# A change to a kernel

A Trainium2 kernel in raw Bass. Each change is traced through the code before it is run; then its result is given, and at the end why.

## The inputs

From the reference program:

~~~python
kernel_name = 'mk_decoder_postln_d1_seqx_r2_4d4750'
~~~

The reference program's inputs, by name, type and shape:

~~~text
x: float32 [16, 256, 512]
ctx_1024: float32 [16, 256, 512]
mask_BxSxS2_ik1: int32 [16, 256, 256]
L0_attn_Wq: float32 [1024, 512]
L0_attn_bq: float32 [1024]
L0_attn_Wk: float32 [1024, 512]
L0_attn_bk: float32 [1024]
L0_attn_Wv: float32 [1024, 512]
L0_attn_bv: float32 [1024]
L0_attn_Wo: float32 [512, 1024]
L0_attn_bo: float32 [512]
L0_xattn_Wv: float32 [512, 64]
L0_xattn_Wk: float32 [512, 64]
L0_xattn_Wq: float32 [512, 64]
L0_xattn_Wo: float32 [64, 512]
L0_xattn_bo: float32 [512]
L0_ffn_gate_weight: float32 [32, 512]
L0_ffn_gate_up_proj: float32 [32, 768, 512]
L0_ffn_down_proj: float32 [32, 512, 384]
~~~

## The kernel

This version passes the check below. Parts that the changes do not touch are left out, as marked.

~~~python
import concourse.bass as bass
from concourse import mybir
from contextlib import ExitStack
import math
F32 = mybir.dt.float32
F16 = mybir.dt.float16
I32 = mybir.dt.int32
ALU = mybir.AluOpType
ACT = mybir.ActivationFunctionType
AX = mybir.AxisListType
P = 128
B, S, D = 16, 256, 512
N = B * S
H, DK = 16, 64
E = H * DK
DC = D // P
EC = E // P
TT = S // P
NX, TOP, CAP, F = 32, 8, 512, 384
FC = F // P
CC = CAP // P
XD = 64
WGU = DC * 2 * F
WDN = FC * D
EPS = 1e-5
LOG_P_SCALE = math.log(4096.0)
SCORE = 1.0 / 8.0
W_SCALE = 256.0
P_SCALE = 4096.0
HV = DK + 1
PT = 4
PARTS = ((0, 0), (0, 1), (1, 0))
# ... lines 33 to 36 left out
def count(b, per, c=0):
    return b * per + c
def past(eng, sem, value):
    if isinstance(value, int) and value <= 0:
        return
    eng.wait_ge(sem, value)
def wait_apart(eng, sem, value, held, times):
    if not isinstance(value, int):
        value = eng.snap(eng.to_reg(value))
    eng.wait_ge(held, times)
    past(eng, sem, value)
def waits_apart(eng, held, times, *waits):
    waits = [(sem, value if isinstance(value, int) else eng.snap(eng.to_reg(value))) for sem, value in waits]
    for sem, value in waits:
        eng.wait_ge(held, times)
        past(eng, sem, value)
def build(nc, xT, x_rows, ctxT, mask, wqT, wkT, wvT, woT, bq, bk, bv, bo,
          x_wv, x_wk, x_wq, x_wo, x_bo, gateT, wguT, wdnT, out):
    ctx = ExitStack()
    with ctx:
        def sb(name, shape, dt=F32):
            return ctx.enter_context(nc.sbuf_tensor(name, shape, dt))
        def sem(name):
            return ctx.enter_context(nc.semaphore(name))
        x2_rows = nc.dram_tensor("x2_rows", [N, D + NX], F32, kind="Internal").ap()
        acc_rows = nc.dram_tensor("acc_rows", [N + CAP, D], F32, kind="Internal").ap()
        XQ, XK, XV = slice(0, XD), slice(XD, 3 * XD), slice(3 * XD, 4 * XD)
        XG = slice(4 * XD, 4 * XD + NX)
        arena_wo = sb("arena_wo", [P, 3 * 2 * DC * E + 2 * EC * D], F16)
        arena_w = arena_wo[:, 0:3 * 2 * DC * E]
# ... lines 67 to 71 left out
        stage = sb("stage", [P, 2, WGU + WDN])
# ... lines 73 to 76 left out
        before = sb("before", [P, P], F16)
# ... lines 78 to 85 left out
        neg_half = sb("neg_half", [P, 4])
# ... lines 87 to 91 left out
        arena_v = sb("arena_v", [P, 2 * TT * H * HV], F16)
        v = arena_v[:, :].rearrange("p (s t h d) -> p s t h d", s=2, t=TT, h=H)
        arena_p = sb("arena_p", [P, 2 * CC * (D + NX)])
        probs = arena_p[:, 0:2048].rearrange("p (b h q k) -> p b h q k", b=2, h=2, q=TT)
        halves = arena_p[:, 2048:4096].bitcast(F16).rearrange("p (b h s n) -> p b h s n", b=2, h=2, s=2)
        pT = stage[:, 0, 0:4096].bitcast(F16).rearrange("p (b h m n) -> p b h m n", b=PT, h=2, m=8)
        o_rows = stage[:, 0, 4096:4608].bitcast(F16).rearrange("p (j s t n) -> p j s t n", j=2, s=2, t=TT)
# ... lines 99 to 105 left out
        arena_r = sb("arena_r", [P, 4, TT, D])
        xr, z, x1, x2 = (arena_r[:, k] for k in range(4))
# ... lines 108 to 117 left out
        ct32 = stage[:, 1, 0:1024].rearrange("p (c n) -> p c n", c=DC)
        ct = sb("ct", [P, 2, DC, S], F16)
        mask_i = sb("mask_i", [P, TT, S], I32)
        mask_add = stage[:, 1, 4096:4608].rearrange("p (t n) -> p t n", t=TT)
        x1T = sb("x1T", [P, 2, DC, S], F16)
# ... lines 123 to 132 left out
        x2T = stage[:, 1, 1024:2048].bitcast(F16).rearrange("p (t m n) -> p t m n", t=TT, m=2 * DC)
# ... lines 134 to 149 left out
        hots = stage[:, 1, 2048:4096].bitcast(F16)
# ... lines 151 to 153 left out
        ends = z[:, :, :].rearrange("p t n -> p (t n)")[:, 0:4 * NX * CC].rearrange("p (k e c) -> p k e c", k=4, e=NX)
        slot_code, tok, tok0, empty = ends[:, 0], ends[:, 1], ends[:, 2], ends[:, 3]
        idx_from = sb("idx_from", [P, NX, CC], I32)
        idx_to = sb("idx_to", [P, NX, CC], I32)
        cur_from = sb("cur_from", [P, 2, CC], I32)
        cur_to = sb("cur_to", [P, 2, CC], I32)
# ... lines 160 to 170 stand in the diff
        ew_dn = ew[:, :, :, WGU:NW].rearrange("p b s (c n) -> p b s c n", c=FC)
        hT = arena_w[:, 4 * NW:4 * NW + 2 * FC * CAP].rearrange("p (s f n) -> p s f n", s=2, f=FC)
        y = arena_o[:, :].bitcast(F32).rearrange("p (b c n) -> p b c n", b=2, c=CC)
        xg = arena_p[:, :].rearrange("p (b c n) -> p b c n", b=2, c=CC)
        xg_parts = arena_p[:, :].bitcast(F16).rearrange("p (b c n) -> p b c n", b=2, c=CC)[:, :, :, 0:2 * D]
# ... lines 176 to 182 stand in the diff
        ps_s = (bank[2:4], bank[4:6])
        ps_o = bank[6][:, 0:4 * HV].rearrange("p (g d) -> p g d", g=4)
        ps_x = bank[7]
        ps_gate = bank[7][:, 0:TT * NX].rearrange("p (t e) -> p t e", t=TT)
        ps_pos = bank[7][:, 0:TT * NX]
        ps_slot = bank[7][0:LOW, :].rearrange("p (e h) -> p e h", e=NX)
        ps_h = (bank[0:2], bank[2:4])
        ps_y = bank[4:8]
# ... lines 191 to 195 left out
        s_const = sem("s_const")
# ... lines 197 to 231 left out
        from_done, cur_done = sem("from_done"), sem("cur_done")
        ld_xg = [sem("ld_xg0"), sem("ld_xg1")]
        xg_turned = [sem("xg_turned0"), sem("xg_turned1")]
        ew_hi, ew_lo_gu, ew_lo_dn = sem("ew_hi"), sem("ew_lo_gu"), sem("ew_lo_dn")
        g_mm, u_mm, silu_done = sem("g_mm"), sem("u_mm"), sem("silu_done")
        h_f32, h_hi, h_lo = sem("h_f32"), sem("h_hi"), sem("h_lo")
# ... lines 238 to 247 stand in the diff
        N_CONST, N_CONSTV = 12, 7
        Q0, K0, V0, Q1, K1, V1, Q2, K2, O0, O1, X3, XO = range(12)
        SETUP = 12
        EH, EQ = E // 2, E // 4
        PIECES = {Q0: (0, 0, EQ), Q1: (0, EQ, EQ), Q2: (0, EH, EH), K0: (1, 0, EQ), K1: (1, EQ, EQ), K2: (1, EH, EH),
                  V0: (2, 0, EH), V1: (2, EH, EH)}
        def piece_place(n):
            if n in (O0, O1):
                return arena_r[:, (2, 0)[n - O0]:(4, 2)[n - O0]].rearrange("p k t n -> p (k t) n")
            if n == X3:
                return stage[:, 1, 2048:2048 + DC * (4 * XD + NX)].rearrange("p (c n) -> p c n", c=DC)
            at = stage[:, :, :].rearrange("p k n -> p (k n)")[:, n % 4 * DC * EH:(n % 4 + 1) * DC * EH]
            if n == XO:
                return at[:, 0:D].unsqueeze(1)
# ... lines 262 to 287 left out
        def cols(r):
            return bass.ds(r * S, S)
        def rows_of(ap, b):
            return ap[bass.ds(b * S, S), :].rearrange("(t p) n -> p t n", p=P)
        block = ctx.enter_context(nc.Block())
        @block.sync
        def _(sp):
            def piece(n, src):
                for dst, one in src:
                    sp.dma_start(dst, one).then_inc(piece_sem(n), 16)
# ... lines 298 to 318 left out
            sp.wait_ge(s_const, N_CONST)
# ... lines 320 to 494 left out
            sp.wait_ge(ew_lo_gu, 1)
            sp.wait_ge(ew_lo_dn, 1)
            load_expert(1, 0)
            def turn_tokens(e, k, landed):
                used = count(e, FC, -FC)
                if not isinstance(e, int):
                    used, landed = sp.snap(sp.to_reg(used)), sp.snap(sp.to_reg(landed))
                sp.wait_ge(s_const, N_CONST)
                past(sp, u_mm, used)
                sp.wait_ge(s_const, N_CONST)
                sp.wait_ge(ld_xg[k], landed)
                for c in range(CC):
                    sp.dma_start_transpose(xgT[k][:, :, c * P:(c + 1) * P], xg_parts[:, k, c, :]).then_inc(xg_turned[k], 16)
# ... lines 508 to 511 left out
            def next_but_one(e, place):
                sp.wait_ge(ew_lo_gu, count(e, 1, 1))
                sp.wait_ge(ew_lo_dn, count(e, 1, 1))
                load_expert(e + 2, place)
            with sp.Fori(1, NX // 2 - 1) as m:
                next_but_one(m * 2 - 1, 0)
                turn_tokens(m * 2, 0, count(m, 64, 64))
                next_but_one(m * 2, 1)
                turn_tokens(m * 2 + 1, 1, count(m, 64, 64))
# ... lines 521 to 538 stand in the diff
                for n, (a, c) in enumerate(PARTS):
                    for i in range(chunks):
                        mm = pe.matmul(out_ap, lhs(a, i), rhs(c, i),
                                       start=(n == 0 and i == 0), stop=(n == 2 and i == chunks - 1))
                return mm
            def half_mm(bank, lhs, rhs, chunks):
                per = chunks // 2
                for n, (a, c) in enumerate(PARTS):
                    for i in range(per):
                        for h in range(2):
                            mm = pe.matmul(bank[h * XD:(h + 1) * XD, 0:S], lhs(a, h * per + i), rhs(c, h * per + i),
                                           start=(n == 0 and i == 0), stop=(n == 2 and i == per - 1),
                                           skip_group_check=True)
                return mm
            def qk_pair(b, j):
                if j == 0:
                    pe.wait_ge(xt_lo, count(b, 1, 1))
                if isinstance(b, int) and b == 0 and j == 0:
                    pe.wait_ge(w_split_lo, K0 + 1)
                if isinstance(b, int) and b == 0 and j in (EC // 4, EC // 2):
                    pe.wait_ge(w_split_lo, (K1 if j == EC // 4 else K2) + 1)
                past(pe, qk_hi, count(b, EC, j))
                for w in range(2):
                    mm = split_mm(ps_qk[:, w * S:(w + 1) * S],
                                  lambda a, i: wqkv[:, w, a, i, j * P:(j + 1) * P],
                                  lambda c, i: xt[:, c, i, :], DC)
                mm.then_inc(qk_mm, 1)
            def scores(b, j):
                past(pe, e_done, count(b, 2 * EC, 2 * j - 2))
                pe.wait_ge(qk_lo, count(b, EC, j + 1))
                pe.wait_ge(s_const, N_CONST)
                for n, (a, c) in enumerate(PARTS):
                    for t in range(TT):
                        for h in range(2):
                            hp = slice(h * DK, (h + 1) * DK)
                            mm = pe.matmul(ps_s[j % 2][h][:, t * S:(t + 1) * S],
# ... lines 575 to 577 left out
                mm.then_inc(s_mm, 1)
            def values(b, g, route):
                half, t = g // 2, g % 2
                if isinstance(b, int) and b == 0 and t == 0:
# ... lines 582 to 589 left out
            def weigh(b, j):
                past(pe, o_done, count(b, EC, j))
                if j in (0, EC // 2):
                    pe.wait_ge(v_lo, count(b, 4, 2 if j == 0 else 4))
                    pe.wait_ge(s_const, N_CONST)
                pe.wait_ge(p_turned[j % PT], count(b, 2 * 32, 32 * (j // PT + 1)))
                for t in range(TT):
                    for h in range(2):
                        for n, (a, c) in enumerate(((0, 0), (1, 0), (0, 1))):
                            for i in range(2):
                                mm = pe.matmul(ps_o[:, 2 * t + h, :], pT[:, j % PT, h, 4 * c + 2 * t + i, :],
                                               v[:, a, i, 2 * j + h, :], start=(n == 0 and i == 0), stop=(n == 2 and i == 1))
                mm.then_inc(pv_mm, 1)
# ... lines 603 to 618 left out
            def turn_x1(b, t, fill):
# ... lines 620 to 626 left out
                for c in range(DC):
                    mm = pe.transpose(x1_bank[t][:, c * P:(c + 1) * P], x1[:, t, c * P:(c + 1) * P], ident[:, :])
                mm.then_inc(x1t_mm, 1)
            def ctx_kv(b):
# ... lines 631 to 636 left out
                for t in range(TT):
                    mm = split_mm(ps_v[:, S + t * XD:S + (t + 1) * XD],
# ... lines 639 to 645 left out
            def cross_scores(b):
# ... lines 647 to 649 left out
                for t in range(TT):
                    mm = split_mm(ps_x[:, t * S:(t + 1) * S], lambda a, i: q2[:, a, t * P:(t + 1) * P],
                                  lambda c, i: k2[:, c, :], 1)
                mm.then_inc(s2_mm, 1)
            def cross_turn(b):
                pe.wait_ge(p2_done, count(b, 1, 1))
                for c in range(2):
                    for t in range(TT):
                        mm = pe.transpose(ps_x[:, c * S + t * P:c * S + (t + 1) * P],
# ... lines 659 to 671 left out
            def gate(b, fill):
# ... lines 673 to 675 left out
                for t in range(TT):
                    mm = split_mm(ps_gate[:, t, :], lambda a, i: x2T[:, t, a * DC + i, :],
                                  lambda c, i: wx[:, c, i, XG], DC)
                mm.then_inc(gate_mm, 1)
            def positions(b, route):
# ... lines 681 to 683 left out
                for t in range(TT):
                    pe.matmul(ps_pos[:, t * NX:(t + 1) * NX], before[:, :], sel[:, t, :], start=True, stop=False)
                    mm = pe.matmul(ps_pos[:, t * NX:(t + 1) * NX], ones[:, :], sel_sum[:, t, :],
                                   start=False, stop=True)
                mm.then_inc(pos_mm, 1)
            def fill_slots(b, route):
# ... lines 690 to 692 left out
                for e in range(NX):
                    for t in range(TT):
                        mm = pe.matmul(ps_slot[:, e, :], hot_low[:, t * NX + e, :], hot_high[:, t * NX + e, :],
# ... lines 696 to 924 left out
            pe.wait_ge(s_const, N_CONST)
# ... lines 926 to 928 left out
            def up_gate(e, k, turned):
                pe.wait_ge(xg_turned[k], turned)
                pe.wait_ge(ew_lo_gu, count(e, 1, 1))
                for f in range(FC):
                    n = FC * k + f
                    past(pe, h_f32, count(e, FC, f - 1))
                    split_mm(ps_h[n % 2][0][:, :], lambda a, i: ew_gu[:, k, a, i, f * P:(f + 1) * P],
                             lambda c, i: xgT[k][:, c * DC + i, :], DC).then_inc(g_mm, 1)
                    split_mm(ps_h[n % 2][1][:, :], lambda a, i: ew_gu[:, k, a, i, F + f * P:F + (f + 1) * P],
                             lambda c, i: xgT[k][:, c * DC + i, :], DC).then_inc(u_mm, 1)
            def down(e, k):
                pe.wait_ge(ew_lo_dn, count(e, 1, 1))
                past(pe, y_done, count(e, CC))
                for f in range(FC):
                    pe.wait_ge(h_lo, count(e, FC, f + 1))
                    for c in range(CC):
                        for n, (a, w) in enumerate(PARTS):
                            mm = pe.matmul(ps_y[c][:, :], hT[:, a, f, c * P:(c + 1) * P], ew_dn[:, k, w, f, :],
                                           start=(f == 0 and n == 0), stop=(f == FC - 1 and n == 2))
                        if f == FC - 1:
                            mm.then_inc(y_mm, 1)
# ... lines 950 to 965 stand in the diff
            with pe.Fori(1, NX // 2 - 1) as m:
# ... lines 967 to 974 stand in the diff
                act.wait_ge(piece_sem(n), piece_loaded(n))
                nc.scalar.activation(piece_split(n, 0), piece_place(n), ACT.Copy, scale=W_SCALE).then_inc(w_split_hi, 1)
            def split_x(b):
                act.wait_ge(ld_x, count(b, 16, 16))
                past(act, qk_mm, count(b, EC))
# ... lines 980 to 985 left out
            def qk_out(b, j):
                past(act, s_mm, count(b, EC, j - 1))
                act.wait_ge(qk_mm, count(b, EC, j + 1))
                for w in range(2):
                    at = slice(w * S, (w + 1) * S)
                    nc.scalar.activation(qk32[:, j % 2, at], ps_qk[:, at], ACT.Identity,
                                         bias=bqkv[:, w, j:j + 1], scale=1.0 / W_SCALE)
                    ins = nc.scalar.activation(qk[:, j % 2, 0, at], ps_qk[:, at], ACT.Identity,
                                               bias=bqkv[:, w, j:j + 1], scale=1.0 / W_SCALE)
                ins.then_inc(qk_hi, 1)
            def exps(b, j):
                past(act, p_lo, count(b, 2 * EC, 2 * j - 2))
                act.wait_ge(s_negd, count(b, EC, j + 1))
                for h in range(2):
                    for t in range(TT):
                        n = 2 * h + t
                        ins = nc.scalar.activation(probs[:, j % 2, h, t, :], ps_s[j % 2][h][:, t * S:(t + 1) * S], ACT.Exp,
                                                   bias=s_neg[:, j % 2, n:n + 1], scale=SCORE)
                    ins.then_inc(e_done, 1)
            def probs_hi(b, j):
                for h in range(2):
                    waits_apart(act, s_const, N_CONST,
# ... lines 1008 to 1011 left out
            def values_hi(b, g):
# ... lines 1013 to 1016 left out
                nc.scalar.activation(v[:, 0, t, half * H // 2:(half + 1) * H // 2, 0:DK],
                                     ps_v[:, :].rearrange("p (h d) -> p h d", d=DK), ACT.Copy,
                                     scale=1.0 / W_SCALE).then_inc(v_hi, 1)
            def split_bv():
                act.wait_ge(ld_bias, 48)
                nc.scalar.activation(bv_parts[:, 0, :], bqkv[:, 2, :], ACT.Copy, scale=W_SCALE).then_inc(bv_hi, 1)
            def x1_hi(b, t):
                act.wait_ge(x1t_mm, count(b, TT, t + 1))
                past(act, q2_mm, count(b, 1))
                nc.scalar.activation(x1T[:, 0, :, t * P:(t + 1) * P],
# ... lines 1027 to 1031 left out
            def kv2_hi(b):
                act.wait_ge(kv_mm, count(b, 1, 1))
                past(act, pv2_mm, count(b, 1))
                nc.scalar.activation(k2[:, 0, :], ps_v[:, 0:S], ACT.Copy, scale=1.0 / W_SCALE).then_inc(kv_hi, 1)
                nc.scalar.activation(v2[:, 0].rearrange("p t n -> p (t n)"), ps_v[:, S:S + TT * XD], ACT.Copy,
                                     scale=1.0 / W_SCALE).then_inc(kv_hi, 1)
            def q2_high(b):
                act.wait_ge(q2_mm, count(b, 1, 1))
                past(act, s2_mm, count(b, 1))
                nc.scalar.activation(q2[:, 0, :], ps_x[:, 0:S], ACT.Copy, scale=1.0 / W_SCALE).then_inc(q2_hi, 1)
# ... lines 1042 to 1047 left out
            def turned2_hi(b):
                act.wait_ge(t2_mm, count(b, 1, 1))
                past(act, pv2_mm, count(b, 1))
                nc.scalar.activation(p2T[:, 0].rearrange("p c n -> p (c n)"), ps_x[:, :], ACT.Copy,
                                     scale=P_SCALE).then_inc(t2_hi, 1)
            def o2_high(b):
                act.wait_ge(pv2_mm, count(b, 1, 1))
                past(act, out2_mm, count(b, TT))
                nc.scalar.activation(o2[:, 0, :], ps_x[:, 0:S], ACT.Copy, scale=1.0 / P_SCALE).then_inc(o2_hi, 1)
            W0 = 32 + 48
            W1 = 48
            GU, DN = slice(0, WGU), slice(WGU, NW)
            def weights_hi(e, k, part, place, loads):
                if part == GU:
                    act.wait_ge(ld_w[place], loads)
                    past(act, y_mm, count(e, CC, -CC))
                nc.scalar.activation(ew[:, k, 0, part], stage[:, place, part], ACT.Copy, scale=W_SCALE).then_inc(ew_hi, 1)
# ... lines 1065 to 1259 left out
            def drain():
# ... lines 1261 to 1277 left out
                weights_hi(0, 0, GU, 0, 32)
                x1_hi(B - 1, 0)
                x1_hi(B - 1, 1)
                q2_high(B - 1)
                weights_hi(0, 0, DN, 0, 32)
                exp2(B - 1)
                turned2_hi(B - 1)
                o2_high(B - 1)
# ... lines 1286 to 1302 stand in the diff
                        act.wait_ge(cur_done, count(e, 2, 2))
# ... lines 1304 to 1322 stand in the diff
            def low(dst, src, hi, scale=1.0):
                return vec.scalar_tensor_tensor(out=dst, in0=src, scalar=scale, in1=hi, op0=ALU.mult, op1=ALU.subtract)
            dve.wait_ge(s_const, N_CONST)
            vec.tensor_copy(before[:, :], before_f32[:, :]).then_inc(s_constv, 1)
            vec.tensor_copy(low_no[:, :], count_i[:, 0:LOW]).then_inc(s_constv, 1)
# ... lines 1328 to 1332 left out
            def piece_lo(n):
                dve.wait_ge(w_split_hi, n + 1)
                low(piece_split(n, 1), piece_place(n), piece_split(n, 0), W_SCALE).then_inc(w_split_lo, 1)
# ... lines 1336 to 1342 left out
            def maxima(b, j):
# ... lines 1344 to 1349 left out
                vec.tensor_scalar(s_neg[:, j % 2, :], s_max[:, j % 2, :], -SCORE, LOG_P_SCALE, ALU.mult, ALU.add).then_inc(s_negd, 1)
            def heads_out(b, j):
# ... lines 1352 to 1355 left out
                vec.tensor_tensor(o32[:, j % 2, :].rearrange("p (g d) -> p g d", g=4), ps_o[:, :, 0:DK],
                                  s_rden[:, j % 2, :].unsqueeze(2).to_broadcast([P, 4, DK]), ALU.mult).then_inc(o_done, 1)
            def values_lo(b, g):
# ... lines 1359 to 1361 left out
                low(v[:, 1, t, hs, 0:DK], ps_v[:, :].rearrange("p (h d) -> p h d", d=DK), v[:, 0, t, hs, 0:DK],
                    1.0 / W_SCALE).then_inc(v_lo, 1)
            def split_bv():
                dve.wait_ge(bv_hi, 1)
                low(bv_parts[:, 1, :], bqkv[:, 2, :], bv_parts[:, 0, :], W_SCALE).then_inc(bv_lo, 1)
            def bias_row():
                dve.wait_ge(bv_mm, 1)
                dve.wait_ge(ld_small, 32)
                vec.scalar_tensor_tensor(out=bo_row[:, :], in0=ps_x[:, :], scalar=1.0 / (W_SCALE * W_SCALE), in1=bo_row[:, :],
                                         op0=ALU.mult, op1=ALU.add).then_inc(bo_done, 1)
            def residual1(b, t):
# ... lines 1373 to 1377 left out
                vec.scalar_tensor_tensor(out=z[:, t, :], in0=ps_v[:, :], scalar=1.0 / W_SCALE, in1=xr[:, t, :],
                                         op0=ALU.mult, op1=ALU.add).then_inc(ln1, 1)
            def moments(b, rows, stats, mv, ve, ln, before_it):
                for t in range(TT):
                    dve.wait_ge(ln, count(b, 7, t + 1))
                    vec.bn_stats(stats[:, t, :], rows[:, t, :]).then_inc(ln, 1)
                for t in range(TT):
                    wait_apart(dve, ln, count(b, 7, TT + t + 1), s_constv, N_CONSTV)
                    vec.bn_aggr(mv[:, t, :], stats[:, t, :]).then_inc(ln, 1)
                past(dve, before_it, count(b, 1))
                dve.wait_ge(ln, count(b, 7, 6))
                vec.tensor_scalar(ve[:, :], mv[:, :, 1], EPS, None, ALU.add).then_inc(ln, 1)
            def norm1(b):
                for t in range(TT):
# ... lines 1392 to 1395 left out
                    vec.scalar_tensor_tensor(out=x1[:, t, :], in0=z[:, t, :], scalar=mv1[:, t, 0:1],
                                             in1=rstd1[:, t:t + 1].to_broadcast([P, D]),
                                             op0=ALU.subtract, op1=ALU.mult).then_inc(x1_done, 1)
            def x1_lo(b, t):
                dve.wait_ge(x1t_hi, count(b, TT, t + 1))
                low(x1T[:, 1, :, t * P:(t + 1) * P], x1_bank[t][:, :].rearrange("p (c n) -> p c n", c=DC),
                    x1T[:, 0, :, t * P:(t + 1) * P]).then_inc(x1t_lo, 1)
# ... lines 1403 to 1405 left out
            def kv2_lo(b):
                dve.wait_ge(kv_hi, count(b, 2, 2))
                low(k2[:, 1, :], ps_v[:, 0:S], k2[:, 0, :], 1.0 / W_SCALE).then_inc(kv_lo, 1)
                low(v2[:, 1].rearrange("p t n -> p (t n)"), ps_v[:, S:S + TT * XD],
                    v2[:, 0].rearrange("p t n -> p (t n)"), 1.0 / W_SCALE).then_inc(kv_lo, 1)
# ... lines 1411 to 1544 left out
            def gate_up_lo(e, k, place):
                weights_lo(e, k, slice(0, WGU), place, 1, ew_lo_gu)
            def down_lo(e, k, place):
                weights_lo(e, k, slice(WGU, NW), place, 2, ew_lo_dn)
# ... lines 1549 to 1730 left out
            def drain():
# ... lines 1732 to 1785 left out
                gate_up_lo(0, 0, 0)
# ... lines 1787 to 1789 left out
                places(B - 1)
                tell_low(B - 1)
                tell_high(B - 1)
                add_slots(B - 1)
                tables(0)
# ... lines 1795 to 1842 stand in the diff
            gp.memset(ident[:, :], 0.0).then_inc(s_const, 1)
            gp.memset(before_f32[:, :], 1.0).then_inc(s_const, 1)
            gp.memset(ones[:, :], 1.0).then_inc(s_const, 1)
            gp.memset(neg_half[:, :], -0.5).then_inc(s_const, 1)
            gp.memset(v[:, 0, :, :, DK], 1.0).then_inc(s_const, 1)
            gp.memset(v[:, 1, :, :, DK], 0.0).then_inc(s_const, 1)
            gp.iota(count_i[:, 0:LOW], [[-1, LOW]], base=0, channel_multiplier=0).then_inc(s_const, 1)
            gp.iota(count_i[:, LOW:LOW + HIGH], [[LOW, HIGH]], base=LOW, channel_multiplier=0).then_inc(s_const, 1)
            gp.iota(count_i[:, LOW + HIGH:LOW + HIGH + TT], [[P, TT]], base=1, channel_multiplier=1).then_inc(s_const, 1)
            gp.iota(spare_i[:, :], [[P, CC]], base=N, channel_multiplier=1).then_inc(s_const, 1)
            pool.wait_ge(s_const, 10)
            gp.affine_select(out=ident[:, :], in_=ident[:, :], compare_op=ALU.not_equal, fill=1.0, base=0,
                             pattern=[[-1, P]], channel_multiplier=1).then_inc(s_const, 1)
            gp.affine_select(out=before_f32[:, :], in_=before_f32[:, :], compare_op=ALU.is_ge, fill=0.0, base=-1,
                             pattern=[[1, P]], channel_multiplier=-1).then_inc(s_const, 1)
            def qk_low(b, j):
                past(pool, s_mm, count(b, EC, j - 1))
                pool.wait_ge(qk_hi, count(b, EC, j + 1))
                gp.tensor_tensor(qk[:, j % 2, 1, :], qk32[:, j % 2, :], qk[:, j % 2, 0, :], ALU.subtract).then_inc(qk_lo, 1)
            def probs_lo(b, j):
                for h in range(2):
                    pool.wait_ge(p_hi, count(b, 2 * EC, 2 * j + h + 1))
                    gp.tensor_tensor(halves[:, j % 2, h, 1, :], probs[:, j % 2, h].rearrange("p t k -> p (t k)"),
                                     halves[:, j % 2, h, 0, :], ALU.subtract).then_inc(p_lo, 1)
            def heads_parts(b, j):
# ... lines 1868 to 1870 left out
                if isinstance(b, int) and b == 0 and g == 0:
                    pool.wait_ge(w_split_hi, Q2 + 1)
                    pool.wait_ge(w_split_lo, Q2 + 1)
                waits_apart(pool, s_const, N_CONST, (o_turned, count(b, EC // 2 * 16, g * 16)), (o_done, count(b, EC, j + 1)))
                rows = o32[:, :, :].rearrange("p j (t n) -> p j t n", t=TT)
                gp.tensor_copy(o_rows[:, :, 0], rows).then_inc(o_hi, 1)
                wait_apart(pool, o_hi, count(b, EC // 2, g + 1), s_const, N_CONST)
                gp.tensor_tensor(o_rows[:, :, 1], rows, o_rows[:, :, 0], ALU.subtract).then_inc(o_lo, 1)
            def add_bias(b):
                if isinstance(b, int) and b == 0:
                    pool.wait_ge(bo_done, 1)
                pool.wait_ge(ld_row, count(b, 16, 16))
                gp.tensor_tensor(xr[:, :, :], xr[:, :, :], bo_row[:, :].unsqueeze(1).to_broadcast([P, TT, D]), ALU.add)\
                  .then_inc(xb_done, 1)
            def mask_rows(b):
                waits_apart(pool, s_const, N_CONST, (s2_dve, count(b, 3, -2)), (ld_mask, count(b, 16, 16)))
                gp.tensor_scalar(mask_add[:, :, :], mask_i[:, :, :], -1.0e9, None, ALU.mult).then_inc(mask_done, 1)
            def rstd(b, ln, dst, ve, done, read):
                pool.wait_ge(ln, count(b, 7, 7))
                past(pool, read, count(b, TT))
                gp.tensor_tensor(dst[:, :], ve[:, :], neg_half[:, 0:TT], ALU.pow).then_inc(done, 1)
            def add_bias2(b):
                pool.wait_ge(x1_done, count(b, TT, TT))
                gp.tensor_tensor(z[:, :, :], x1[:, :, :], xbo_row[:, :].unsqueeze(1).to_broadcast([P, TT, D]), ALU.add)\
                  .then_inc(x1b_done, 1)
            def normalise2(b):
                pool.wait_ge(r2_done, count(b, 1, 1))
                gp.tensor_tensor(p2[:, :, :], p2[:, :, :], rden2[:, :].unsqueeze(2).to_broadcast([P, TT, S]), ALU.mult)\
                  .then_inc(p2_done, 1)
            def zero_spare():
                pool.wait_ge(s_constv, N_CONSTV)
                pool.dma_start(acc_rows[N:N + CAP, :].rearrange("(c p) n -> p c n", p=P),
                               slots[:, :, :].rearrange("p e h -> p (e h)").unsqueeze(1)
                               .to_broadcast([P, CC, D])).then_inc(st_zero, 16)
# ... lines 1905 to 2040 left out
            def column(dst, k, src, e, done):
                gp.tensor_copy(dst[:, k, :], src[:, bass.ds(e, 1), :].rearrange("p a c -> p (a c)")).then_inc(done, 1)
            def column_out(e, k):
                column(cur_to, k, idx_to, e, cur_done)
            def weights_out(e, k):
                past(pool, y_done, count(e, CC, -CC))
                gp.tensor_copy(cur_w[:, k, :], xg[:, k, :, bass.ds(D + e, 1)].rearrange("p c a -> p (c a)")).then_inc(cur_done, 1)
            def gather(e, k):
                column(cur_from, k, idx_from, e, from_done)
                wait_apart(pool, from_done, count(e, 1, 1), s_const, N_CONST)
                for c in range(CC):
                    gp.indirect_dma_start(xg[:, k, c, :], None, x2_rows,
                                          bass.IndirectOffsetOnAxis(ap=cur_from[:, k, c:c + 1], axis=0)).then_inc(ld_xg[k], 16)
            def scatter(e, k):
                for c in range(CC):
                    wait_apart(pool, y_done, count(e, CC, c + 1), s_const, N_CONST)
                    gp.indirect_dma_start(acc_rows, bass.IndirectOffsetOnAxis(ap=cur_to[:, k, c:c + 1], axis=0),
                                          y[:, k, c, :], None, compute_op=ALU.add).then_inc(st_y, 16)
            def expert(e, k, ahead, further, turned):
                pool.wait_ge(s_const, N_CONST)
                pool.wait_ge(xg_turned[k], turned)
                weights_out(e, k)
                if further:
                    wait_apart(pool, cur_done, count(e, 2, 2), s_const, N_CONST)
                    gather(e + 2, k)
                past(pool, st_y, count(e, 64))
# ... lines 2067 to 2072 stand in the diff
            pool.wait_ge(st_w, B * 16)
            pool.wait_ge(st_zero, 16)
            pool.wait_ge(pv_mm, B * EC)
            gather(0, 0)
            gather(1, 1)
            column_out(0, 0)
            pool.wait_ge(table, 2 * TABLE)
            expert(0, 0, True, True, 64)
            expert(1, 1, True, True, 64)
# ... lines 2082 to 2094 stand in the diff
           L0_attn_Wo, L0_attn_bo, L0_xattn_Wv, L0_xattn_Wk, L0_xattn_Wq, L0_xattn_Wo, L0_xattn_bo,
           L0_ffn_gate_weight, L0_ffn_gate_up_proj, L0_ffn_down_proj):
    import numpy as np
    import concourse.bacc as bacc
    from concourse.bass_utils import run_bass_kernel_spmd
    a = np.asarray
    rows = lambda m: a(m).reshape(N, -1)
    cols = lambda m: a(m).reshape(EC, P).T
    given = {
        "xT": rows(x).T, "x_rows": rows(x), "ctxT": rows(ctx_1024).T, "mask": rows(mask_BxSxS2_ik1),
        "wqT": a(L0_attn_Wq).T, "wkT": a(L0_attn_Wk).T, "wvT": a(L0_attn_Wv).T, "woT": a(L0_attn_Wo).T,
        "bq": cols(L0_attn_bq), "bk": cols(L0_attn_bk), "bv": cols(L0_attn_bv), "bo": a(L0_attn_bo),
        "x_wv": a(L0_xattn_Wv), "x_wk": a(L0_xattn_Wk), "x_wq": a(L0_xattn_Wq), "x_wo": a(L0_xattn_Wo),
        "x_bo": a(L0_xattn_bo), "gateT": a(L0_ffn_gate_weight).T,
        "wguT": a(L0_ffn_gate_up_proj).transpose(0, 2, 1), "wdnT": a(L0_ffn_down_proj).transpose(0, 2, 1),
    }
# ... lines 2111 to 2117 stand in the diff
~~~

## The check

Each version is built for the chip and then run in the instruction-level simulator with its race detector on. The run must end, and the outputs must be finite and agree with the reference within bounds. A version can fail by a data race, a semaphore race, a deadlock, NaN or inf, wrong values, a read of memory that it has not written, or a refusal by the build. The simulator fills memory that was never written with NaN and refuses most reads of bytes that still belong to an earlier tile. The race detector takes semaphore waits and drains, with what follows from them, as order. Queue order serves between TensorE's matmuls and transposes, except in the row-tile case below; on another engine it does not order a compute instruction's write after an earlier compute instruction's read, whatever the distance. It also counts as data races, when nothing orders them, two engines on one PSUM bank and 32-partition quadrant, reads included; two matmuls from different row tiles of one tiling mode into one bank and quadrant; and two Pool instructions in which different Q7 cores both read or both write the same 16 partitions, the cores being counted from each operand's start partition. A wait on an engine's compute instruction covers its earlier compute instructions. Most reads of SBUF or PSUM bytes last written under another tensor's name are refused, padding included.

## Change 1, to the kernel above

~~~diff
--- before.py
+++ after.py
@@ -160,11 +160,13 @@
         cur_w = sb("cur_w", [P, 2, CC])
         GT = 4
         GROUPS = N // (GT * P)
-        per3 = xr[:, :, :].rearrange("p t n -> p (t n)")
-        stats3 = per3[:, 0:6 * GROUPS * GT].rearrange("p (g t k) -> p g t k", g=GROUPS, t=GT)
-        mv3 = per3[:, 6 * GROUPS * GT:8 * GROUPS * GT].rearrange("p (g t k) -> p g t k", g=GROUPS, t=GT)
-        ve3, neg_mean3, rstd3, shift3 = (per3[:, k * GROUPS * GT:(k + 1) * GROUPS * GT]
-                                         .rearrange("p (g t) -> p g t", g=GROUPS) for k in range(8, 12))
+        LATE = 2
+        SETS = GROUPS + LATE
+        per3 = x1T[:, :, :, :].rearrange("p s c n -> p (s c n)").bitcast(F32)
+        stats3 = per3[:, 0:6 * SETS * GT].rearrange("p (g t k) -> p g t k", g=SETS, t=GT)
+        mv3 = per3[:, 6 * SETS * GT:8 * SETS * GT].rearrange("p (g t k) -> p g t k", g=SETS, t=GT)
+        ve3, neg_mean3, rstd3, shift3 = (per3[:, k * SETS * GT:(k + 1) * SETS * GT]
+                                         .rearrange("p (g t) -> p g t", g=SETS) for k in range(8, 12))
         NW = WGU + WDN
         ew = arena_w[:, 0:4 * NW].rearrange("p (b s n) -> p b s n", b=2, s=2)
         ew_gu = ew[:, :, :, 0:WGU].rearrange("p b s (c f) -> p b s c f", c=DC)
@@ -176,7 +178,14 @@
         xgT = [a[:, 0:2 * DC * CAP].rearrange("p (m n) -> p m n", m=2 * DC) for a in (arena_v, arena_x)]
         act32 = arena_a[:, :].bitcast(F32).rearrange("p (k b n) -> p k b n", k=2, b=2)
         silu, h32 = act32[:, 0], act32[:, 1]
-        rows3 = arena_wo[:, :].bitcast(F32).rearrange("p (g t n) -> p g t n", g=GROUPS, t=GT)
+        by_rows = lambda ap: ap.rearrange("p (t n) -> p t n", t=GT)
+        WIDE = GT * D
+        rows3 = (by_rows(stage[:, 1, 0:WIDE]), by_rows(stage[:, 1, WIDE:2 * WIDE]),
+                 arena_r[:, 2:4].rearrange("p k t n -> p (k t) n"),
+                 by_rows(stage[:, 0, 0:WIDE]), by_rows(stage[:, 0, WIDE:2 * WIDE]),
+                 by_rows(arena_v[:, 0:2 * WIDE].bitcast(F32)),
+                 by_rows(arena_w[:, 0:2 * WIDE].bitcast(F32)), by_rows(arena_w[:, 2 * WIDE:4 * WIDE].bitcast(F32)))
+        old = (arena_r[:, 0:2].rearrange("p k t n -> p (k t) n"), by_rows(arena_p[:, 0:WIDE]))
         bank = [ctx.enter_context(nc.psum_tensor(f"bank{i}", [P, 512], F32)) for i in range(8)]
         ps_qk = bank[0]
         ps_v = bank[1]
@@ -238,10 +247,11 @@
         y_mm, y_done = sem("y_mm"), sem("y_done")
         st_y = sem("st_y")
         st_zero = sem("st_zero")
-        HALF = GROUPS // 2
-        ld_acc = [sem(f"ld_acc{k}") for k in range(HALF)]
+        ld_acc = [sem(f"ld_acc{k}") for k in range(GROUPS)]
+        ld_old = [sem("ld_old0"), sem("ld_old1")]
         ln3, ln3_rstd, out_done = sem("ln3"), sem("ln3_rstd"), sem("out_done")
         st_out = sem("st_out")
+        late_done, st_late = sem("late_done"), sem("st_late")
         RT = 25
         SHARED, POS_READ, CODED = 14, 17, 24
         TABLE = 11
@@ -521,18 +531,33 @@
             next_but_one(NX - 3, 0)
             turn_tokens(NX - 2, 0, NX // 2 * 64)
             turn_tokens(NX - 1, 1, NX // 2 * 64)
-            sp.wait_ge(st_y, NX * 64)
-            sp.wait_ge(y_done, NX * CC)
             def group_rows(ap, g):
-                return ap[bass.ds(g * GT * P, GT * P), :].rearrange("(t p) n -> p t n", p=P)
-            for g in range(GROUPS):
-                if g >= HALF:
-                    sp.wait_ge(ld_acc[g % HALF], 16)
-                sp.dma_start(rows3[:, g], group_rows(acc_rows, g)).then_inc(ld_acc[g % HALF], 16)
-            for g in range(GROUPS):
+                return ap[bass.ds(g * GT * P, GT * P), :].rearrange("(p t) n -> p t n", p=P)
+            def load_group(g):
+                sp.dma_start(rows3[g], group_rows(acc_rows, g)).then_inc(ld_acc[g], 16)
+            def store_group(g):
                 sp.wait_ge(out_done, (g + 1) * GT)
-                sp.dma_start(group_rows(out, g), rows3[:, g]).then_inc(st_out, 16)
+                sp.dma_start(group_rows(out, g), rows3[g]).then_inc(st_out, 16)
+            sp.wait_ge(st_y, (NX - LATE) * 64)
+            sp.wait_ge(ew_lo_gu, NX - 1)
+            sp.wait_ge(ew_lo_dn, NX - 1)
+            load_group(0)
+            load_group(1)
+            load_group(2)
+            sp.wait_ge(ew_lo_gu, NX)
+            sp.wait_ge(ew_lo_dn, NX)
+            load_group(3)
+            load_group(4)
+            sp.wait_ge(u_mm, (NX - 1) * FC)
+            load_group(5)
+            store_group(0)
+            sp.wait_ge(y_mm, (NX - 1) * CC)
+            load_group(6)
+            load_group(7)
+            for g in range(1, GROUPS):
+                store_group(g)
             sp.wait_ge(st_out, GROUPS * 16)
+            sp.wait_ge(st_late, LATE * 64)
         @block.tensor
         def _(pe):
             def split_mm(out_ap, lhs, rhs, chunks):
@@ -950,16 +975,6 @@
             def expert(e, k, turned):
                 up_gate(e, k, turned)
                 down(e, k)
-            def down_last(e, k):
-                pe.wait_ge(ew_lo_dn, count(e, 1, 1))
-                pe.wait_ge(y_done, count(e, CC))
-                pe.wait_ge(h_lo, count(e, FC, FC))
-                for c in range(CC):
-                    for f in range(FC):
-                        for n, (a, w) in enumerate(PARTS):
-                            mm = pe.matmul(ps_y[c][:, :], hT[:, a, f, c * P:(c + 1) * P], ew_dn[:, k, w, f, :],
-                                           start=(f == 0 and n == 0), stop=(f == FC - 1 and n == 2))
-                    mm.then_inc(y_mm, 1)
             pe.wait_ge(warm, WARM_START + sum(WARM_ROUTE) + WARM[0] + WARM[1])
             expert(0, 0, 64)
             expert(1, 1, 64)
@@ -967,8 +982,7 @@
                 expert(m * 2, 0, count(m, 64, 64))
                 expert(m * 2 + 1, 1, count(m, 64, 64))
             expert(NX - 2, 0, NX // 2 * 64)
-            up_gate(NX - 1, 1, NX // 2 * 64)
-            down_last(NX - 1, 1)
+            expert(NX - 1, 1, NX // 2 * 64)
         @block.scalar
         def _(act):
             def piece_hi(n):
@@ -1286,17 +1300,13 @@
                 parts_high(B - 1)
                 gate_exp(B - 1)
             rounds(act, ramp, work, drain)
-            def expert(e, k, ahead, loads):
-                if ahead and not (isinstance(e, int) and e == 0):
-                    weights_hi(e + 1, 1 - k, GU, k, loads)
-                for f in range(FC):
-                    n = FC * k + f
-                    act.wait_ge(g_mm, count(e, FC, f + 1))
-                    past(act, h_f32, count(e, FC, f - 1))
-                    nc.scalar.activation(silu[:, n % 2, :], ps_h[n % 2][0][:, :], ACT.Silu, scale=1.0 / W_SCALE)\
-                      .then_inc(silu_done, 1)
-                    if f == 0 and ahead:
-                        weights_hi(e + 1, 1 - k, DN, k, loads)
+            def gate_out(e, k, f):
+                n = FC * k + f
+                act.wait_ge(g_mm, count(e, FC, f + 1))
+                past(act, h_f32, count(e, FC, f - 1))
+                nc.scalar.activation(silu[:, n % 2, :], ps_h[n % 2][0][:, :], ACT.Silu, scale=1.0 / W_SCALE)\
+                  .then_inc(silu_done, 1)
+            def rows_out(e, k):
                 for c in range(CC):
                     act.wait_ge(y_mm, count(e, CC, c + 1))
                     if c == 0:
@@ -1304,19 +1314,47 @@
                         past(act, st_y, count(e, 64, -64))
                     nc.scalar.activation(y[:, k, c, :], ps_y[c][:, :], ACT.Copy,
                                          scale=cur_w[:, k, c:c + 1]).then_inc(y_done, 1)
+            def expert(e, k, ahead, loads):
+                if ahead and not (isinstance(e, int) and e == 0):
+                    weights_hi(e + 1, 1 - k, GU, k, loads)
+                for f in range(FC):
+                    gate_out(e, k, f)
+                    if f == 0 and ahead:
+                        weights_hi(e + 1, 1 - k, DN, k, loads)
+                rows_out(e, k)
+            def scaled(n, dst, rows, done):
+                act.wait_ge(ln3_rstd, 2 * (n + 1))
+                for t in range(GT):
+                    nc.scalar.activation(dst[:, t, :], rows[:, t, :], ACT.Identity, bias=shift3[:, n, t:t + 1],
+                                         scale=rstd3[:, n, t:t + 1]).then_inc(done, 1)
+            def group(n, g):
+                scaled(n, rows3[g], rows3[g], out_done)
+            def late(n, k):
+                scaled(n, old[k], y[:, k], late_done)
             weights_hi(1, 1, GU, 0, 64)
             expert(0, 0, True, 64)
             expert(1, 1, True, 32)
             with act.Fori(1, NX // 2 - 1) as m:
                 expert(m * 2, 0, True, count(m, 32, 64))
                 expert(m * 2 + 1, 1, True, count(m, 32, 32))
-            expert(NX - 2, 0, True, count(NX // 2 - 1, 32, 64))
-            expert(NX - 1, 1, False, 0)
-            for g in range(GROUPS):
-                act.wait_ge(ln3_rstd, 2 * (g + 1))
-                for t in range(GT):
-                    nc.scalar.activation(rows3[:, g, t, :], rows3[:, g, t, :], ACT.Identity, bias=shift3[:, g, t:t + 1],
-                                         scale=rstd3[:, g, t:t + 1]).then_inc(out_done, 1)
+            weights_hi(NX - 1, 1, GU, 0, count(NX // 2 - 1, 32, 64))
+            gate_out(NX - 2, 0, 0)
+            weights_hi(NX - 1, 1, DN, 0, count(NX // 2 - 1, 32, 64))
+            gate_out(NX - 2, 0, 1)
+            gate_out(NX - 2, 0, 2)
+            group(0, 0)
+            group(1, 1)
+            gate_out(NX - 1, 1, 0)
+            group(2, 2)
+            gate_out(NX - 1, 1, 1)
+            group(3, 3)
+            gate_out(NX - 1, 1, 2)
+            group(4, 4)
+            group(5, 5)
+            late(6, 0)
+            group(7, 6)
+            late(8, 1)
+            group(9, 7)
         @block.vector
         def _(dve):
             vec = nc.vector
@@ -1795,48 +1833,81 @@
                 tables(1)
             dve.wait_ge(s_constv, N_CONSTV)
             rounds(dve, ramp, work, drain)
+            def up_out(e, k, f):
+                n = FC * k + f
+                dve.wait_ge(u_mm, count(e, FC, f + 1))
+                dve.wait_ge(silu_done, count(e, FC, f + 1))
+                past(dve, h_lo, count(e, FC, f - 1))
+                vec.scalar_tensor_tensor(out=h32[:, n % 2, :], in0=ps_h[n % 2][1][:, :], scalar=1.0 / W_SCALE,
+                                         in1=silu[:, n % 2, :], op0=ALU.mult, op1=ALU.mult).then_inc(h_f32, 1)
+                if f == 0:
+                    past(dve, y_mm, count(e, CC))
+                dve.wait_ge(h_f32, count(e, FC, f + 1))
+                vec.tensor_copy(hT[:, 0, f, :], h32[:, n % 2, :]).then_inc(h_hi, 1)
+                dve.wait_ge(h_hi, count(e, FC, f + 1))
+                vec.tensor_tensor(hT[:, 1, f, :], h32[:, n % 2, :], hT[:, 0, f, :], ALU.subtract).then_inc(h_lo, 1)
             def expert(e, k, ahead):
                 first = isinstance(e, int) and e == 0
                 if ahead and not first:
                     gate_up_lo(e + 1, 1 - k, k)
                 for f in range(FC):
-                    n = FC * k + f
                     if first and f == 0:
                         gate_up_lo(1, 1, 0)
-                    dve.wait_ge(u_mm, count(e, FC, f + 1))
-                    dve.wait_ge(silu_done, count(e, FC, f + 1))
-                    past(dve, h_lo, count(e, FC, f - 1))
-                    vec.scalar_tensor_tensor(out=h32[:, n % 2, :], in0=ps_h[n % 2][1][:, :], scalar=1.0 / W_SCALE,
-                                             in1=silu[:, n % 2, :], op0=ALU.mult, op1=ALU.mult).then_inc(h_f32, 1)
-                    if f == 0:
-                        past(dve, y_mm, count(e, CC))
-                    dve.wait_ge(h_f32, count(e, FC, f + 1))
-                    vec.tensor_copy(hT[:, 0, f, :], h32[:, n % 2, :]).then_inc(h_hi, 1)
-                    dve.wait_ge(h_hi, count(e, FC, f + 1))
-                    vec.tensor_tensor(hT[:, 1, f, :], h32[:, n % 2, :], hT[:, 0, f, :], ALU.subtract).then_inc(h_lo, 1)
+                    up_out(e, k, f)
                     if f == 0 and ahead and not first:
                         down_lo(e + 1, 1 - k, k)
                 if first:
                     down_lo(1, 1, 0)
+            def add_rows(e, k):
+                for c in range(CC):
+                    dve.wait_ge(y_mm, count(e, CC, c + 1))
+                    if c == 0:
+                        dve.wait_ge(cur_done, count(e, 2, 2))
+                        dve.wait_ge(ld_old[k], CC * 16)
+                    vec.scalar_tensor_tensor(out=y[:, k, c, :], in0=ps_y[c][:, :], scalar=cur_w[:, k, c:c + 1],
+                                             in1=old[k][:, c, :], op0=ALU.mult, op1=ALU.add).then_inc(y_done, 1)
+            LN = 2 * GT + 2
+            def spread(n, rows):
+                for t in range(GT):
+                    vec.bn_stats(stats3[:, n, t, :], rows[:, t, :]).then_inc(ln3, 1)
+                for t in range(GT):
+                    dve.wait_ge(ln3, count(n, LN, t + 1))
+                    vec.bn_aggr(mv3[:, n, t, :], stats3[:, n, t, :]).then_inc(ln3, 1)
+                dve.wait_ge(ln3, count(n, LN, 2 * GT))
+                vec.tensor_scalar(ve3[:, n, :], mv3[:, n, :, 1], EPS, None, ALU.add).then_inc(ln3, 1)
+                vec.tensor_scalar(neg_mean3[:, n, :], mv3[:, n, :, 0], -1.0, None, ALU.mult).then_inc(ln3, 1)
+            def group(n, g):
+                dve.wait_ge(ld_acc[g], 16)
+                spread(n, rows3[g])
+            def late(n, e, k):
+                dve.wait_ge(y_done, count(e, CC, CC))
+                spread(n, y[:, k])
             down_lo(0, 0, 0)
             expert(0, 0, True)
             expert(1, 1, True)
             with dve.Fori(2, NX - 3, 2) as e:
                 expert(e, 0, True)
                 expert(e + 1, 1, True)
-            expert(NX - 2, 0, True)
-            expert(NX - 1, 1, False)
-            LN = 2 * GT + 2
-            for g in range(GROUPS):
-                dve.wait_ge(ld_acc[g % HALF], 16 * (g // HALF + 1))
-                for t in range(GT):
-                    vec.bn_stats(stats3[:, g, t, :], rows3[:, g, t, :]).then_inc(ln3, 1)
-                for t in range(GT):
-                    dve.wait_ge(ln3, count(g, LN, t + 1))
-                    vec.bn_aggr(mv3[:, g, t, :], stats3[:, g, t, :]).then_inc(ln3, 1)
-                dve.wait_ge(ln3, count(g, LN, 2 * GT))
-                vec.tensor_scalar(ve3[:, g, :], mv3[:, g, :, 1], EPS, None, ALU.add).then_inc(ln3, 1)
-                vec.tensor_scalar(neg_mean3[:, g, :], mv3[:, g, :, 0], -1.0, None, ALU.mult).then_inc(ln3, 1)
+            gate_up_lo(NX - 1, 1, 0)
+            up_out(NX - 2, 0, 0)
+            down_lo(NX - 1, 1, 0)
+            up_out(NX - 2, 0, 1)
+            group(0, 0)
+            up_out(NX - 2, 0, 2)
+            group(1, 1)
+            add_rows(NX - 2, 0)
+            group(2, 2)
+            up_out(NX - 1, 1, 0)
+            group(3, 3)
+            up_out(NX - 1, 1, 1)
+            group(4, 4)
+            up_out(NX - 1, 1, 2)
+            group(5, 5)
+            late(6, NX - 2, 0)
+            group(7, 6)
+            add_rows(NX - 1, 1)
+            late(8, NX - 1, 1)
+            group(9, 7)
         @block.gpsimd
         def _(pool):
             gp = nc.gpsimd
@@ -2067,6 +2138,26 @@
                 if ahead:
                     column_out(e + 1, 1 - k)
                 scatter(e, k)
+            def gather_old(e, k):
+                pool.wait_ge(st_y, e * 64)
+                for c in range(CC):
+                    gp.indirect_dma_start(old[k][:, c, :], None, acc_rows,
+                                          bass.IndirectOffsetOnAxis(ap=cur_to[:, k, c:c + 1], axis=0)).then_inc(ld_old[k], 16)
+            def put_rows(e, k):
+                for c in range(CC):
+                    wait_apart(pool, y_done, count(e, CC, c + 1), s_const, N_CONST)
+                    gp.indirect_dma_start(acc_rows, bass.IndirectOffsetOnAxis(ap=cur_to[:, k, c:c + 1], axis=0),
+                                          y[:, k, c, :], None).then_inc(st_y, 16)
+            def scales(n):
+                pool.wait_ge(ln3, (n + 1) * (2 * GT + 2))
+                gp.tensor_tensor(rstd3[:, n, :], ve3[:, n, :], neg_half[:, :], ALU.pow).then_inc(ln3_rstd, 1)
+                pool.wait_ge(ln3_rstd, 2 * n + 1)
+                gp.tensor_tensor(shift3[:, n, :], neg_mean3[:, n, :], rstd3[:, n, :], ALU.mult).then_inc(ln3_rstd, 1)
+            def put_late(n, k):
+                for c in range(CC):
+                    wait_apart(pool, late_done, n * CC + c + 1, s_const, N_CONST)
+                    gp.indirect_dma_start(out, bass.IndirectOffsetOnAxis(ap=cur_to[:, k, c:c + 1], axis=0),
+                                          old[k][:, c, :], None).then_inc(st_late, 16)
             pool.wait_ge(table, TABLE)
             pool.wait_ge(st_x2, B * 16)
             pool.wait_ge(st_parts, B * 16)
@@ -2082,13 +2173,26 @@
             with pool.Fori(1, NX // 2 - 1) as m:
                 expert(m * 2, 0, True, True, count(m, 64, 64))
                 expert(m * 2 + 1, 1, True, True, count(m, 64, 64))
-            expert(NX - 2, 0, True, False, NX // 2 * 64)
-            expert(NX - 1, 1, False, False, NX // 2 * 64)
-            for g in range(GROUPS):
-                pool.wait_ge(ln3, (g + 1) * (2 * GT + 2))
-                gp.tensor_tensor(rstd3[:, g, :], ve3[:, g, :], neg_half[:, :], ALU.pow).then_inc(ln3_rstd, 1)
-                pool.wait_ge(ln3_rstd, 2 * g + 1)
-                gp.tensor_tensor(shift3[:, g, :], neg_mean3[:, g, :], rstd3[:, g, :], ALU.mult).then_inc(ln3_rstd, 1)
+            pool.wait_ge(xg_turned[0], NX // 2 * 64)
+            weights_out(NX - 2, 0)
+            pool.wait_ge(cur_done, count(NX - 2, 2, 2))
+            pool.wait_ge(st_y, (NX - 2) * 64)
+            column_out(NX - 1, 1)
+            gather_old(NX - 2, 0)
+            pool.wait_ge(xg_turned[1], NX // 2 * 64)
+            weights_out(NX - 1, 1)
+            scales(0)
+            scales(1)
+            put_rows(NX - 2, 0)
+            scales(2)
+            pool.wait_ge(cur_done, count(NX - 1, 2, 2))
+            gather_old(NX - 1, 1)
+            for n in range(3, SETS):
+                scales(n)
+            pool.wait_ge(st_out, GROUPS * 16)
+            put_late(0, 0)
+            pool.wait_ge(st_late, CC * 16)
+            put_late(1, 1)
 INS = ["xT", "x_rows", "ctxT", "mask", "wqT", "wkT", "wvT", "woT", "bq", "bk", "bv", "bo",
        "x_wv", "x_wk", "x_wq", "x_wo", "x_bo", "gateT", "wguT", "wdnT"]
 def kernel(x, ctx_1024, mask_BxSxS2_ik1, L0_attn_Wq, L0_attn_bq, L0_attn_Wk, L0_attn_bk, L0_attn_Wv, L0_attn_bv,
@@ -2111,7 +2215,7 @@
     given = {k: np.ascontiguousarray(m) for k, m in given.items()}
     nc = bacc.Bacc("TRN2", target_bir_lowering=False, num_devices=1)
     args = [nc.dram_tensor(k, given[k].shape, mybir.dt.from_np(given[k].dtype), kind="ExternalInput").ap() for k in INS]
-    out = nc.dram_tensor("out", [N, D], F32, kind="ExternalOutput").ap()
+    out = nc.dram_tensor("out", [N + CAP, D], F32, kind="ExternalOutput").ap()
     build(nc, *args, out)
     r = run_bass_kernel_spmd(nc, [given], core_ids=[0])
-    return r.results[0]["out"].reshape(B, S, D)
+    return r.results[0]["out"][0:N].reshape(B, S, D)
~~~

### Trace

1. The diff, hunk by hunk.
- Statistics move from `xr` to `per3` over `x1T`, with `SETS = 10`.
- `rows3` becomes eight views over `stage`, `arena_r[:, 2:4]`, `arena_v` and `arena_w`; `old` is `arena_r[:, 0:2]` and `arena_p[:, 0:2048]`.
- Semaphores: eight `ld_acc`, plus `ld_old`, `late_done`, `st_late`.
- SP: accumulator loads start after `st_y >= (NX - LATE) * 64`; rows are mapped `(p t)`.
- PE: `down_last` is replaced by `expert`.
- ACT and DVE: the last two experts are unrolled and mixed with `group` and `late`; `add_rows` evacuates y with the old rows added.
- Pool: `gather_old`, `put_rows`, `scales`, `put_late`.
- `out` grows to `N + CAP` rows; the host slices it.

2. Sizes. `per3` needs 12*10*4 = 480 fp32 and `x1T` gives 2*4*256/2 = 1024. `WIDE` = 2048. A stage place has 3072+1536 = 4608, so two views fit. `arena_v` has 2*2*16*65 = 4160 fp16 and 4096 are used. `arena_w` views cover 0:8192, inside buffer 0 of `ew` (2*4608 = 9216), clear of `hT` at 18432. `arena_p` has 4352, and `old[1]` takes 2048 of the 2176 that `xg[:, 0]` spans. All fit.

3. Is each landing area free? Expert 30's weights sit in place 1, expert 31's in place 0 (`next_but_one(NX - 3, 0)`). Groups 0 and 1 wait for `ew_lo_* >= 31`, groups 3 and 4 for 32. Group 5 overwrites `xgT[0]` after `u_mm >= 93`, which is expert 30's last up matmul. Groups 6 and 7 overwrite `ew` buffer 0 after `y_mm >= 124`, the end of expert 30's down. The SBUF reuse is ordered.

4. Are `old` and `xg` in conflict? `gather_old(31, 1)` writes `xg[:, 0]`. Its earlier readers are the transposes (`xg_turned[0] >= 1024`) and `weights_out(30, 0)`, covered by `cur_done >= 64`. `weights_out(31, 1)` reads from column 2176 on. No overlap remains. `late` writes `old[0]` after `ln3_rstd >= 14`, which follows `add_rows(30, 0)` on DVE through `ln3 >= 70`. That closes the reuse.

5. y and cur buffers. `add_rows(30, 0)` rewrites `y[:, 0]`, last read by scatter 28; `ld_old[0] >= 64` follows Pool's `st_y >= 1920`, so that scatter has landed. `column_out(31, 1)` follows the same wait, so scatter 29 has finished with `cur_to[:, 1]`. `cur_done` stands at 31+31 = 62 for expert 30 and 64 for expert 31, equal to the waits.

6. PSUM. PE fills banks 4 to 7 and increments `y_mm` at each bank's last matmul; DVE waits for `y_mm >= 120 + c + 1`. Expert 31's down waits for `y_done >= 124`. `add_rows` has one PSUM input and SBUF others, so it is legal.

7. Could the tail deadlock? DVE `group(0, 0)` needs load 0, which needs `st_y` 1920 and `ew_lo` 31. `add_rows(30)` needs `ld_old[0]`, issued before Pool reaches `scales(0)`. Pool's `scales(0)` and `scales(1)` need `ln3` 10 and 20, both before `add_rows` on DVE. `put_rows(30)` then gets `y_done` 121 to 124. ACT `group(2, 2)` needs `ln3_rstd` 6, after `put_rows(30)`. SP's `store_group(0)` needs `out_done` 4, before load 6. `gather_old(31)` needs `st_y` 1984 = 31*64, met by `put_rows(30)`. `put_late` needs `st_out` 128, met after `group(9, 7)`. `st_late` ends at 128. Nothing is circular.

8. Values. The plan lets the groups use incomplete rows and then overwrites rows of experts 30 and 31 through `put_late`. A token of both experts gets expert 31's version last, since `st_late >= 64` separates the two, and `gather_old(31)` sees expert 30's put. Loads and stores share the `(p t)` mapping. Stale or mixed values in group rows do not reach the final result.

9. DRAM `out`: stores finish (`st_out >= 128`) before `put_late(0, 0)`. Ordered.

10. DRAM `acc_rows`: what orders the group loads with `put_rows(30, 0)`? The old code had `sp.wait_ge(st_y, NX * 64)` before any load. The new loads wait only for 1920, which covers experts 0 to 29. The put writes `acc_rows` at `cur_to[:, 0]` once `y_done >= 121 + c`. Loads 0 and 1 come before it, because `scales(1)` needs `ln3 >= 20`, and DVE reached that after `ld_acc[1] >= 16`. For load 2, DVE waits for `ld_acc[2]` in `group(2, 2)`, after `add_rows(30, 0)` has incremented `y_done`. Pool's `scales(2)` also comes after the put. So nothing puts load 2's completion before the put, and SP does not wait for `st_y` 1984 before issuing it.

11. Loads 3 and 4 wait for `ew_lo_*` 32, load 5 for `u_mm` 93, loads 6 and 7 for `y_mm` 124. None follows the put's completion, and the put waits for none of their `ld_acc`. Load 6 and the put both start off expert 30's `y_mm`. The Trainium skill's DMA page states that DMAs on the same engines are not ordered without the completion semaphore.

12. Do the bytes overlap? Groups 2 to 7 span rows 1024 to 4095. Expert 30 takes up to 512 tokens of 4096; with eight of 32 experts per token, many are expected past row 1024. Real rows are therefore read by SP and written by Pool's DMA unordered. The final overwrite repairs the value and does not order the accesses. The slot assignment lines are left out, but tokens confined to the first 1024 rows would be exceptional.

13. Weighing. SBUF, PSUM, semaphore counts and progress close. The values would come out right. The one open pair is the plain read of `acc_rows` groups 2 to 7 against the indirect write in `put_rows(NX - 2, 0)`, without order on any schedule. A race detector that follows DRAM should be expected to report it; the doubt is whether it tracks the indirect rows. The forecast is a data race.

Verdict before the run: it fails with a data race (chance of passing: 38 in 100).

### Result

The version failed with a data race.

~~~text
RaceCondition: Single-core race (core 0)
WRITE(acc_rows) without proper synchronization with prior op READ(acc_rows) that updates ld_acc2 to 16, but this WRITE only waited on ld_acc2 >= 0. Both are SDMA packets (numbered per (queue, engine) ring, over the whole run, in the order their producers registered them): prior is packets on HWDGE queue of SP (qSPDynamicHW) engines 0,1,2,3,4,5,6,7,8,9,10,11,12,13,14,15 (#680 on engine 0); current is packet #256 on SWDGE queue 0 (qPoolDynamic) engine 8: different DMA queues, and nothing but a waited semaphore orders packets across queues. Remedy: wait the earlier DMA's semaphore before issuing  [cut]
Prior Instruction I-1329 :  SP DMACopy out=[dt.float32@arena_r_set+2048:[[4096, 128], [1, 2048]]] in=[dt.float32@acc_rows_set+524288:[[2048, 128], [1, 2048]]] queue=qSPDynamicHW mode=Copy oob_is_err=True cce_op=AluOpType.bypass single_packet=False ant_dge_precooked=True  update:S[ld_acc2]+=16
Current Instruction I-10835 :  PL DMACopy out=[dt.float32@acc_rows_set:[[512, 4608], [1, 512]]] in=[dt.float32@arena_wo_set+13824:[[16384, 128], [1, 512]], dt.int32@cur_to_set+3:[[8, 128], [1, 1]], R[Pool_last_index_10833]] queue=qPoolDynamic mode=Copy oob_is_err=True cce_op=AluOpType.bypass single_packet=False ant_dge_precooked=False  update:S[st_y]+=16
~~~

## Trying a fix

Steps 10 to 12 found it: I-1329 is `load_group(2)` reading rows from 1024 (offset 524288), I-10835 is `put_rows(NX - 2, 0)` at c = 3, waiting on ld_acc2 >= 0. The put must wait for every `ld_acc`; delaying the loads would undo the overlap. The remedy text is cut.

~~~diff
--- before.py
+++ after.py
@@ -2184,4 +2184,6 @@
             scales(0)
             scales(1)
+            for g in range(GROUPS):
+                pool.wait_ge(ld_acc[g], 16)
             put_rows(NX - 2, 0)
             scales(2)
~~~

Each `ld_acc[g]` receives 16 once, so the waits put all eight reads before the four writes. The risk is a cycle: loads 6 and 7 need `out_done` 4 and `y_mm` 124. These rest on `scales(0)` and expert 30's down, both free of the put, so none forms. The second late gather (`gather_old(31, 1)`) and the late stores were never reached; their counts close on paper, but a hidden race there remains possible. Chance of passing: 85 in 100.

The patched version passed the check.

The patched version passed: the run confirms that the eight waits close the reported race and that no cycle forms; it was not run on a chip. The patch cures the fault. It gives up the overlap of the put with loads 2 to 7. "The put must wait for every `ld_acc`" is too strong: `scales(1)` already implies loads 0 and 1, so those two waits add no order.

## Why change 1 failed

The loads run on SP's DMA queue and the put on Pool's. As the message says, only a waited semaphore orders packets across queues, and the Trainium skill's page "DMA: Bandwidth & Descriptors" gives the completion semaphore as the order to rely on. Before the change, `sp.wait_ge(st_y, NX * 64)` put every load after every scatter.

By the code, the output on a chip should survive (not run): a row mixed by the race belongs to expert 30, rows are normalised separately, and `put_late(0, 0)` rewrites the same rows after `st_out` 128.

The trace in hindsight. The forecast was right. Step 10 decided it, and it holds: the wait for load 2 on DVE stands after `add_rows(30, 0)`, so the put does not depend on it.

Step 12 rested on a guess about routing, the slot lines being left out. The message shows that the detector does check the indirect write. It prints the write as `[[512, 4608], [1, 512]]`, all 4608 rows of `acc_rows`, but does not say whether the rows actually indexed were compared, so that part of step 13's doubt stays open. Loads 3 to 7, which step 11 lists against the put, are likely the same fault but are not named. The patched version waits for all of them.

To carry over. When a change lets loads of a DRAM tensor start before its last indirect writes, check each load that can touch the written rows. With the two on different DMA queues, as here, either the load waits for the write's completion, or the write comes after a wait that shows the load complete, made directly or carried by another engine's semaphore as `scales(1)` does for loads 0 and 1. A consumer's wait that the write does not depend on does not count.
